# Flow control on the Pool queue's indirect scatters of token rows into the expert regions

A Trainium2 kernel in raw Bass, reviewed for correctness before it was run.

## The reference

~~~python
import numpy as np
import jax
import jax.numpy as jnp
def _softmax(x, axis=-1):
    return jax.nn.softmax(x, axis=axis)
def _gelu(x):
    return jax.nn.gelu(x, approximate=True)
def _silu(x):
    return jax.nn.silu(x)
def _sigmoid(x):
    return jax.nn.sigmoid(x)
def _layernorm(x, axis=-1, eps=1e-05):
    m = jnp.mean(x, axis=axis, keepdims=True)
    v = jnp.var(x, axis=axis, keepdims=True)
    return (x - m) / jnp.sqrt(v + eps)
def _scatter_add(tgt, idx, src, axis=0):
    return tgt.at[idx].add(src)
def _segment_sum(src, seg, n):
    return jax.ops.segment_sum(src, seg, n)
kernel_name = 'mk_flamingo_gated_d1_seqx_r8_892359'
def setup_inputs(seed: int=0):
    np.random.seed(seed)
    _w = jnp.asarray
    def _rec_inputs():
        import jax
        import jax.numpy as jnp
        _rk = jax.random.key(seed)
        x = 0.5 + 0.2887 * jax.random.normal(jax.random.fold_in(_rk, 1), (4, 256, 256), jnp.float32)
        _lenS = 256 - jax.random.randint(jax.random.fold_in(_rk, 7), (4,), 0, max(1, 256 // 4) + 1, jnp.int32)
        _lenS2 = 256 - jax.random.randint(jax.random.fold_in(_rk, 8), (4,), 0, max(1, 256 // 4) + 1, jnp.int32)
        _ctx_512P = jax.random.normal(jax.random.fold_in(_rk, 11), (4, 16, 64), jnp.float32)
        _ctx_512c = jax.random.dirichlet(jax.random.fold_in(_rk, 511), 0.3 * jnp.ones((16,), jnp.float32), (4, 256))
        _ctx_512t = jnp.einsum('bsk,bkd->bsd', _ctx_512c, _ctx_512P)
        _ctx_512t = _ctx_512t * jax.lax.rsqrt(jnp.mean(jnp.square(_ctx_512t)) + 1e-12) * 0.953939
        ctx_512 = 7.22013e-05 + 1.00017 * (_ctx_512t + 0.3 * jax.random.normal(jax.random.fold_in(_rk, 611), (4, 256, 64), jnp.float32))
        _g = jax.random.normal(jax.random.fold_in(_rk, 9001), (2, 1), jnp.float32)
        _g = jnp.sign(_g) * jnp.maximum(jnp.abs(_g), 1.0) + (_g == 0) * 1.0
        g_xattn = _g[0]
        g_ffn = _g[1]
        return (x, ctx_512, g_xattn, g_ffn)
    x, ctx_512, g_xattn, g_ffn = _rec_inputs()
    def _L0_xattn_setup():
        import jax, jax.numpy as jnp
        import numpy as np
        P_ASEM = 0.6
        key = jax.random.key(seed)
        k1, k2, k3 = jax.random.split(key, 3)
        B, N, D = (8, 256, 64)
        x = jax.random.normal(k1, (B, N, D), dtype=jnp.float32)
        adj = jax.random.uniform(k2, (B, N, N), dtype=jnp.float32)
        bound = 1.0 / np.sqrt(2 * D)
        W = jax.random.uniform(k3, (1, 2 * D), dtype=jnp.float32, minval=-bound, maxval=bound)
        b = jnp.zeros((1,), dtype=jnp.float32)
        return {'x': x, 'adj': adj, 'W': W, 'b': b}
    _L0_xattn_all = _L0_xattn_setup()
    _L0_xattn_in = {k: v for k, v in _L0_xattn_all.items() if k in ('W', 'b')}
    del _L0_xattn_all
    def _L0_ffn_setup():
        import jax, jax.numpy as jnp
        import numpy as np
        H = 256
        M = 176
        E = 32
        TOPK = 6
        G = 8
        TOPK_G = 4
        SH = 2
        B, S = (1, 128)
        key = jax.random.key(seed)
        ks = jax.random.split(key, 9)
        sc = 0.02
        return {'x': jax.random.normal(ks[0], (B, S, H), dtype=jnp.float32), 'w_router': jax.random.normal(ks[1], (H, E), dtype=jnp.float32) * sc, 'corr_bias': jax.random.normal(ks[2], (E,), dtype=jnp.float32) * 0.1, 'gate_w': jax.random.normal(ks[3], (E, H, M), dtype=jnp.float32) * sc, 'up_w': jax.random.normal(ks[4], (E, H, M), dtype=jnp.float32) * sc, 'down_w': jax.random.normal(ks[5], (E, M, H), dtype=jnp.float32) * sc, 'sh_gate_w': jax.random.normal(ks[6], (H, M * SH), dtype=jnp.float32) * sc, 'sh_up_w': jax.random.normal(ks[7], (H, M * SH), dtype=jnp.float32) * sc, 'sh_down_w': jax.random.normal(ks[8], (M * SH, H), dtype=jnp.float32) * sc}
    _L0_ffn_all = _L0_ffn_setup()
    _L0_ffn_in = {k: v for k, v in _L0_ffn_all.items() if k in ('w_router', 'corr_bias', 'gate_w', 'up_w', 'down_w', 'sh_gate_w', 'sh_up_w', 'sh_down_w')}
    del _L0_ffn_all
    return {'x': x, 'ctx_512': ctx_512, 'g_xattn': g_xattn, 'g_ffn': g_ffn, 'L0_xattn_W': _L0_xattn_in['W'], 'L0_xattn_b': _L0_xattn_in['b'], 'L0_ffn_w_router': _L0_ffn_in['w_router'], 'L0_ffn_corr_bias': _L0_ffn_in['corr_bias'], 'L0_ffn_gate_w': _L0_ffn_in['gate_w'], 'L0_ffn_up_w': _L0_ffn_in['up_w'], 'L0_ffn_down_w': _L0_ffn_in['down_w'], 'L0_ffn_sh_gate_w': _L0_ffn_in['sh_gate_w'], 'L0_ffn_sh_up_w': _L0_ffn_in['sh_up_w'], 'L0_ffn_sh_down_w': _L0_ffn_in['sh_down_w']}
def reference(x, ctx_512, g_xattn, g_ffn, L0_xattn_W, L0_xattn_b, L0_ffn_w_router, L0_ffn_corr_bias, L0_ffn_gate_w, L0_ffn_up_w, L0_ffn_down_w, L0_ffn_sh_gate_w, L0_ffn_sh_up_w, L0_ffn_sh_down_w):
    import jax
    import jax.numpy as jnp
    def _L0_xattn_ref(x, adj, W, b):
        import jax, jax.numpy as jnp
        import numpy as np
        P_ASEM = 0.6
        D = x.shape[-1]
        Wi = W[:, :D]
        Wj = W[:, D:]
        si = jnp.einsum('bnd,d->bn', x, Wi[0])
        sj = jnp.einsum('bnd,d->bn', x, Wj[0])
        xij = jax.nn.sigmoid(si[:, :, None] + sj[:, None, :] + b[0])
        return P_ASEM * xij + (1.0 - P_ASEM) * adj
    def _L0_ffn_ref(x, w_router, corr_bias, gate_w, up_w, down_w, sh_gate_w, sh_up_w, sh_down_w):
        import jax, jax.numpy as jnp
        import numpy as np
        H = 256
        M = 176
        E = 32
        TOPK = 6
        G = 8
        TOPK_G = 4
        SH = 2
        B, S = (1, 128)
        b, s, h = x.shape
        xf = x.reshape(-1, h)
        T = xf.shape[0]
        logits = xf @ w_router
        scores = jax.nn.sigmoid(logits)
        sfc = scores + corr_bias
        grp = sfc.reshape(T, G, E // G)
        top2, _ = jax.lax.top_k(grp, 2)
        group_scores = top2.sum(-1)
        _, gidx = jax.lax.top_k(group_scores, TOPK_G)
        group_mask = jax.nn.one_hot(gidx, G, dtype=jnp.float32).sum(axis=1) > 0
        score_mask = jnp.repeat(group_mask, E // G, axis=1)
        masked = jnp.where(score_mask, sfc, -jnp.inf)
        _, topk_idx = jax.lax.top_k(masked, TOPK)
        topk_w = jnp.take_along_axis(scores, topk_idx, axis=1)
        combine = jnp.zeros((T, E), dtype=x.dtype).at[jnp.arange(T)[:, None], topk_idx].add(topk_w)
        g = jnp.einsum('th,ehm->etm', xf, gate_w)
        u = jnp.einsum('th,ehm->etm', xf, up_w)
        eo = jnp.einsum('etm,emh->eth', jax.nn.silu(g) * u, down_w)
        routed = jnp.einsum('te,eth->th', combine, eo)
        shared = jax.nn.silu(xf @ sh_gate_w) * (xf @ sh_up_w) @ sh_down_w
        return (routed + shared).reshape(b, s, h)
    x = x + jnp.tanh(g_xattn[0]) * _L0_xattn_ref(ctx_512, _layernorm(x, axis=-1), L0_xattn_W, L0_xattn_b)
    x = x + jnp.tanh(g_ffn[0]) * _L0_ffn_ref(_layernorm(x, axis=-1), L0_ffn_w_router, L0_ffn_corr_bias, L0_ffn_gate_w, L0_ffn_up_w, L0_ffn_down_w, L0_ffn_sh_gate_w, L0_ffn_sh_up_w, L0_ffn_sh_down_w)
    return x
_drawn_inputs = setup_inputs
def setup_inputs(seed=0):
    import zlib
    import numpy as np
    out = dict(_drawn_inputs(seed))
    spreads = {}
    factors = {'L0_ffn_w_router': 4.16,
     'L0_ffn_corr_bias': 3.511,
     'L0_ffn_gate_w': 2.938,
     'L0_ffn_up_w': 2.907,
     'L0_ffn_down_w': 2.915,
     'L0_ffn_sh_gate_w': 2.894,
     'L0_ffn_sh_up_w': 2.829,
     'L0_ffn_sh_down_w': 2.845}
    for name, (base, spread) in spreads.items():
        noise = np.random.default_rng([zlib.crc32(name.encode()), seed]).standard_normal(out[name].shape)
        drawn = base * np.exp(spread * noise) if base else spread * noise
        out[name] = jnp.asarray(drawn.astype(out[name].dtype))
    for name, factor in factors.items():
        out[name] = (out[name] * factor).astype(out[name].dtype)
    return out
~~~

## The kernel before

This version passed the check below.

Parts that the change does not touch are left out, as marked.

~~~python
import math
from contextlib import ExitStack
import concourse.bass as bass
from concourse import mybir
F32 = mybir.dt.float32
BF16 = mybir.dt.bfloat16
I32 = mybir.dt.int32
ALU = mybir.AluOpType
ACT = mybir.ActivationFunctionType
X = mybir.AxisListType.X
P = 128
P_ASEM = 0.6
EPS = 1e-5
TOPK = 6
GROUPS = 8
TOPK_GROUPS = 4
ROUND = 16
XRING = 8
YRING = ROUND
SUMS = 3
ABSENT = -3.0e38
CHOSEN = 3.0e38
BARRED = -1.0e30
def gated_xattn_moe(nc, x, ctx, g_xattn, g_ffn, w_adj, b_adj, w_router, corr_bias, gate_w, up_w, down_w,
                    sh_gate_w, sh_up_w, sh_down_w, out):
    B, N, H = x.shape
    D = ctx.shape[2]
    E, _, M = gate_w.shape
    T = B * N
    J = T // P
    HALVES = N // P
    K = H // P
    I = 2
    MI = M // I
    MS = sh_gate_w.shape[1]
    CHUNKS = [slice(c, min(c + P, MS)) for c in range(0, MS, P)]
    C = len(CHUNKS)
    PER = E // GROUPS
    PAIRS = T * TOPK
    TILES = (PAIRS - E) // P + E
    ROUNDS = -(-TILES // ROUND)
    LEAST = -(-PAIRS // (P * ROUND)) - 1
    ROW = H + E + 1
    PAIR = 2 * T + P
    HOME = PAIR // 4
    GROUP = J // B
    JH = J // 2
    REST = 16 * (J - JH) * TOPK
    BATCH = E // 8
    FETCH = {t: t - XRING + (t > XRING) for t in range(XRING, 2 * ROUND)}
    SEGS = 3
    SOON = E - BATCH
    FLOW = 3
    GUARDS = 8
    AHEAD = 6
    INTO = [s % SUMS for s in range(ROUND - 4)] + [0, 1, 0, 1]
    LEFT = sorted(range(SUMS), key=lambda i: max(s for s in range(ROUND) if INTO[s] == i))
    PLACED = [range(0, GROUP), range(GROUP, JH), range(JH, J)]
    with ExitStack() as stack:
        def sb(name, shape, dt=F32):
            return stack.enter_context(nc.sbuf_tensor(name, shape, dt))
        def bank(name):
            return stack.enter_context(nc.psum_tensor(name, [P, 512], F32))
        def sem(name):
            return stack.enter_context(nc.semaphore(name))
        rows_dram = nc.dram_tensor("rows_dram", [E // 2 * PAIR + P, ROW], F32, kind="Internal").ap()
        sums_dram = [nc.dram_tensor(f"sum{i}_dram", [T + P, H], F32, kind="Internal").ap() for i in range(SUMS)]
# ... lines 68 to 77 left out
        ctxT = xnT[0:D, 0, :]
        xg_own = sb("xg", [P, XRING - JH, ROW])
        xg = [xg_own[:, i, :] for i in range(XRING - JH)] + [rows[:, j, :] for j in range(JH)]
        ident = sb("ident", [P, P])
        before = sb("before", [P, P], BF16)
# ... lines 83 to 110 left out
        best = sb("best", [P, J, 8])
        key = sb("key", [P, J, E + 8 - TOPK])
        mark = sb("mark", [P, J, E + 8 - TOPK])
        chosen = sb("chosen", [P, J, E])
        chosen_b = sb("chosen_b", [P, J, E], BF16)
# ... lines 116 to 133 left out
        tile_of = sb("tile_of", [P, 2])
        tiles = sb("tiles", [2, P], I32)
        low = sb("low", [P, P])
        lean = low
        high = sb("high", [P, P])
        round_at = sb("round_at", [1, ROUNDS - 2])
        round_is = sb("round_is", [1, ROUNDS - 2])
        last_f = sb("last_f", [1, 1])
        last_i = sb("last_i", [1, 1], I32)
        idx = sb("idx", [P, YRING], I32)
        wt = sb("wt", [P, YRING])
        sgate_flat = sgate[:, :, :].rearrange("p k m -> p (k m)")
        sg = sgate_flat[:, 0:2 * M].rearrange("p (a m) -> p a m", a=2)
        h = sgate_flat[:, 2 * M:4 * M].rearrange("p (a m) -> p a m", a=2)
        hT = sup[:, :, :].rearrange("p k m -> p (k m)")[:, 0:4 * P].rearrange("p (a k t) -> p a k t", a=2, k=2)
        xT = sdown[:, :, :].rearrange("p i c -> p (i c)")[:, 0:4 * P].rearrange("p (s k t) -> p s k t", s=2, k=K)
        y = ([xnT[:, k, s * H:(s + 1) * H] for k in range(K) for s in range(T // H)]
             + [w[:, :, :].rearrange("p j e -> p (j e)")[:, 0:H] for w in (scores, chosen, key, mark)]
             + [rows[:, j, 0:H] for j in range(JH, J)])
        ON_ROWS = YRING - (J - JH)
        late = wgu[:, E - BATCH:E, :, :, :].rearrange("p e g k m -> p (e g k m)")
        sh = late[:, 0:2 * C * GROUP * P].rearrange("p (a c t) -> p a c t", a=2, c=C)
        work = late[:, 2 * C * GROUP * P:2 * C * GROUP * P + 4 * H].rearrange("p (a c) -> p a c", a=4)
        ctx_sb = work[:, 0:2, :].rearrange("p a (b d) -> p (a b) d", d=D)
        sig = work
        sfc = comb
        pair = chosen[:, :, :].rearrange("p j e -> p (j e)").rearrange("p (a b) -> p a b", a=4)
        sums = [wgu[:, i * 4:i * 4 + 3, :, :, :].rearrange("p e g k m -> p (e g k m)")[:, 0:J * H].rearrange("p (j c) -> p j c", c=H)
                for i in range(SUMS)]
        pX = [bank(f"pX{i}") for i in range(2)]
        pG = [bank(f"pG{i}") for i in range(2)]
        pH = [bank(f"pH{i}") for i in range(2)]
        pY = [bank(f"pY{i}") for i in range(2)]
        sj_banks = [pG[0], pG[1], pY[0], pY[1]]
        si_banks, warm_bank = pX, pH[1]
        pos_banks = [pH[0][:, 2 * P:4 * P], pH[0], pH[1]]
        count_bank = pH[1][:, 4 * E:6 * E]
        tiles_bank, limit_bank = pH[0][0:2, 0:P], pH[0][:, P:2 * P]
        s_xin = [sem(f"s_xin{b}") for b in range(B)]
        s_ctx, s_wadj, s_gates, s_cb, s_wr, s_shw = (sem(n) for n in
            ("s_ctx", "s_wadj", "s_gates", "s_cb", "s_wr", "s_shw"))
        s_expw = [sem(f"s_expw{i}_{part}") for i in range(8) for part in range(3)]
        s_ready = sem("s_ready")
        s_const, s_clear = sem("s_const"), sem("s_clear")
        s_guard = [sem(f"s_guard{i}") for i in range(GUARDS)]
        s_dve, s_pool, s_table = sem("s_dve"), sem("s_pool"), sem("s_table")
        s_tanh, s_ctxT, s_ctxTc, s_wide, s_sj, s_sib = (sem(n) for n in
            ("s_tanh", "s_ctxT", "s_ctxTc", "s_wide", "s_sj", "s_sib"))
        s_var, s_rstd, s_sig, s_x1 = sem("s_var"), sem("s_rstd"), sem("s_sig"), sem("s_x1")
        s_xn, s_xnT, s_xnTc, s_logit, s_score = (sem(n) for n in ("s_xn", "s_xnT", "s_xnTc", "s_logit", "s_score"))
        s_chosen, s_pos, s_slot, s_tile_of, s_tableT, s_tiles = (sem(n) for n in
            ("s_chosen", "s_pos", "s_slot", "s_tile_of", "s_tableT", "s_tiles"))
        s_scat, s_rest, s_placed = sem("s_scat"), sem("s_rest"), sem("s_placed")
        s_shg, s_shs, s_shh, s_shy, s_shyc = (sem(n) for n in ("s_shg", "s_shs", "s_shh", "s_shy", "s_shyc"))
        s_gu, s_silu, s_h, s_hT, s_hTc, s_y, s_yc = (sem(n) for n in
            ("s_gu", "s_silu", "s_h", "s_hT", "s_hTc", "s_y", "s_yc"))
        s_xT, s_xTc, s_taken = sem("s_xT"), sem("s_xTc"), sem("s_taken")
        s_go, s_passed = sem("s_go"), sem("s_passed")
        s_load = [sem(f"s_load{i}") for i in range(XRING)]
        s_add = [sem(f"s_add{i}") for i in range(YRING)]
        s_sums = [[sem(f"s_sum{i}_{b}") for b in range(B)] for i in range(SUMS)]
        s_fin, s_out = sem("s_fin"), sem("s_out")
        x_rows = x.rearrange("b (h p) c -> p (b h) c", p=P)
        out_rows = out.rearrange("b (h p) c -> p (b h) c", p=P)
        block = stack.enter_context(nc.Block())
        def load_last(eng):
            return eng.value_load(last_i[0:1, 0:1], min_val=LEAST - 1, max_val=ROUNDS - 2) + 1
        def load(eng, t, s, all_placed=False):
            v = eng.value_load(tiles[1:2, bass.ds(t, 1)], min_val=0, max_val=4 * (E // 2 * PAIR - P) + SEGS - 1)
            at = v >> 2
            known = isinstance(t, int)
            if not all_placed:
                eng.wait_ge(s_placed, (v & 3) + 1)
                eng.sem_inc(s_passed, 1)
            if not known or t >= XRING:
                eng.wait_ge(s_xT, t - (XRING - 1))
                if not known:
                    eng.sem_inc(s_passed, 1)
                eng.wait_ge(s_taken, t - (XRING - 1))
                if not known:
                    eng.sem_inc(s_passed, 1)
            eng.dma_start(xg[s % XRING], rows_dram[bass.ds(at, P), :]).then_inc(s_load[s % XRING], 16)
        @block.sync
        def _(sp):
            def weights_there(n):
                sp.wait_ge(s_expw[n], 16)
                if n % 3 == 2:
                    sp.sem_inc(s_ready, BATCH)
            sp.dma_start(ctx_sb, ctx.rearrange("b (h p) d -> p (b h) d", p=P)).then_inc(s_ctx, 16)
            for b in range(B):
                sp.dma_start(xs[:, b * HALVES:(b + 1) * HALVES, :],
                             x_rows[:, b * HALVES:(b + 1) * HALVES, :]).then_inc(s_xin[b], 16)
            sp.dma_start(cb[:, :], corr_bias.partition_broadcast(P)).then_inc(s_cb, 16)
            sp.dma_start(wr[:, :, :], w_router.rearrange("(p k) e -> p k e", k=K)).then_inc(s_wr, 16)
            sp.dma_start(sgate[:, :, :], sh_gate_w.rearrange("(p k) m -> p k m", k=K)).then_inc(s_shw, 16)
            sp.dma_start(sup[:, :, :], sh_up_w.rearrange("(p k) m -> p k m", k=K)).then_inc(s_shw, 16)
            for i, c in enumerate(CHUNKS):
                sp.dma_start(sdown[0:c.stop - c.start, i, :], sh_down_w[c, :]).then_inc(s_shw, 16)
            def weights(i, part):
                n = 3 * i + part
                if n >= FLOW:
                    weights_there(n - FLOW)
                es = slice(i * BATCH, (i + 1) * BATCH)
                if part == 0:
                    sp.dma_start(wd[:, es, :, :].rearrange("p e i c -> p e (i c)"),
                                 down_w[es].rearrange("e (p i) c -> p e (i c)", i=I)).then_inc(s_expw[n], 16)
                else:
                    if i == 7 and part == 1:
                        sp.wait_ge(s_x1, J)
                        sp.wait_ge(s_shy, J)
                    sp.dma_start(wgu[:, es, part - 1, :, :].rearrange("p e k m -> p e (k m)"),
                                 (gate_w, up_w)[part - 1][es].rearrange("e (p k) m -> p e (k m)", k=K)).then_inc(s_expw[n], 16)
            for i in range(AHEAD):
                for part in range(3):
                    weights(i, part)
            sp.wait_ge(s_tiles, 1)
            sp.wait_ge(s_scat, 16 * JH * TOPK)
            for t in range(XRING // 2, XRING):
                load(sp, t, t)
            for i in range(AHEAD, 8):
                for part in range(3):
                    weights(i, part)
            def guard(i):
                es = slice(i * E // 2 // GUARDS, (i + 1) * E // 2 // GUARDS)
                if i >= 2:
                    sp.wait_ge(s_guard[i - 2], 16)
                sp.dma_start(rows_dram[0:E // 2 * PAIR, :].rearrange("(e q) c -> q e c", q=PAIR)[T:T + P, es, :],
                             zeros[:, :].unsqueeze(1).to_broadcast([P, E // 2 // GUARDS, ROW])).then_inc(s_guard[i], 16)
            sp.wait_ge(s_const, 3)
            for n in range(24 - FLOW, 24):
                weights_there(n)
            for i in range(GUARDS):
                guard(i)
            for i in range(GUARDS - 2, GUARDS):
                sp.wait_ge(s_guard[i], 16)
            sp.wait_ge(s_placed, 2)
            sp.sem_inc(s_placed, 1)
            last = load_last(sp)
            with sp.Fori(2, ROUNDS) as i:
                with sp.If(i < last + 1):
                    for s in range(ROUND):
                        load(sp, i * ROUND + s, s, all_placed=True)
            sp.wait_ge(s_gu, last * ROUND + ROUND)
            sp.sem_inc(s_passed, 1)
            for i in LEFT:
                for s in [s for s in range(ROUND) if INTO[s] == i]:
                    sp.wait_ge(s_add[s], (last + 1) * 16)
                    sp.sem_inc(s_passed, 1)
                for b in range(B):
                    js = slice(b * HALVES, (b + 1) * HALVES)
                    sp.dma_start(sums[i][:, js, :],
                                 sums_dram[i][0:T, :].rearrange("(j p) c -> p j c", p=P)[:, js, :]).then_inc(s_sums[i][b], 16)
            for b in range(B):
                sp.wait_ge(s_fin, b + 1)
                sp.dma_start(out_rows[:, b * HALVES:(b + 1) * HALVES, :],
                             xs[:, b * HALVES:(b + 1) * HALVES, :]).then_inc(s_out, 16)
            sp.wait_ge(s_out, 16 * B)
        @block.gpsimd
        def _(pool):
            made = [0]
            def chain(ins):
                made[0] += 1
                ins.then_inc(s_pool, 1)
                pool.wait_ge(s_pool, made[0])
            def number(to, pattern, base, channel):
                n = math.prod(size for _, size in pattern)
                chain(pool.iota(iota_i[0:to.shape[0], 0:n], pattern=pattern, base=base, channel_multiplier=channel))
                chain(pool.tensor_copy(to, iota_i[0:to.shape[0], 0:n]))
            chain(pool.memset(ident[:, :], 0.0))
            pool.affine_select(out=ident[:, :], in_=ident[:, :], compare_op=ALU.not_equal, fill=1.0,
                               base=0, pattern=[[-1, P]], channel_multiplier=1).then_inc(s_const, 1)
            pool.memset(power[:, :], -0.5)
            pool.memset(ones[:, :], 1.0)
            chain(pool.memset(before[:, :], 0.0))
            pool.affine_select(out=before[:, :], in_=before[:, :], compare_op=ALU.is_ge, fill=1.0,
                               base=0, pattern=[[-1, P]], channel_multiplier=1).then_inc(s_const, 1)
            number(part_f[:, :], [[0, 1]], 0, 1)
            number(dump_f[:, :], [[0, 1]], T, 1)
            number(region[:, :], [[PAIR, E // 2], [P + 1, 2]], T, 0)
            number(sign[:, :], [[0, E // 2], [2, 2]], -1, 0)
            number(expert[:, :], [[1, E]], 0, 0)
            number(round_at[:, :], [[ROUND, ROUNDS - 2]], 2 * ROUND, 0)
            chain(pool.iota(iota_i[:, :], pattern=[[1, P]], base=0, channel_multiplier=0))
            chain(pool.memset(zeros[:, :], 0.0))
            pool.iota(rows[:, :, H + E:ROW].bitcast(I32).rearrange("p j o -> p (j o)"), pattern=[[P, J]], base=0,
                      channel_multiplier=1).then_inc(s_const, 1)
            for i, g in enumerate((slice(0, GROUP), slice(GROUP, J))):
                pool.wait_ge(s_var, i + 1)
                pool.tensor_tensor(out=rstd[:, g], in0=rstd[:, g], in1=power[:, g], op=ALU.pow).then_inc(s_rstd, 1)
            def second_rstd(b):
                g = slice(b * GROUP, (b + 1) * GROUP)
                pool.wait_ge(s_var, b + 3)
                pool.tensor_tensor(out=rstd2[:, g], in0=rstd2[:, g], in1=power[:, g], op=ALU.pow).then_inc(s_rstd, 1)
            for b in range(2):
                second_rstd(b)
            for i in range(SUMS):
                pool.dma_start(sums_dram[i].rearrange("(j p) c -> p j c", p=P),
                               zeros[:, 0:H].unsqueeze(1).to_broadcast([P, J + 1, H])).then_inc(s_clear, 16)
            def place(j, k):
                done = s_scat if j < JH else s_rest
                pool.indirect_dma_start(rows_dram[:, :], bass.IndirectOffsetOnAxis(ap=row_i[:, j, k:k + 1], axis=0),
                                        rows[:, j, :], None).then_inc(done, 16)
            def add(t, s, i):
                prior = [n for n in range(-ROUND, s) if INTO[n % ROUND] == INTO[s]][-1]
                if isinstance(t, int) and prior < 0:
                    pool.wait_ge(s_clear, 16 * SUMS)
                else:
                    pool.wait_ge(s_add[prior % ROUND], 16 * i + (16 if prior >= 0 else 0))
                pool.wait_ge(s_yc, t + 1)
                pool.sem_inc(s_go, 1)
                pool.indirect_dma_start(sums_dram[INTO[s]][:, :], bass.IndirectOffsetOnAxis(ap=idx[:, s:s + 1], axis=0),
                                        y[s], None, compute_op=ALU.add).then_inc(s_add[s], 16)
            for j in range(JH):
                pool.wait_ge(s_slot, 1 + [j in js for js in PLACED].index(True))
                for k in range(TOPK):
                    place(j, k)
                    if j == 0 and k in (1, 3):
                        second_rstd(2 + k // 2)
            pool.wait_ge(s_slot, 3)
            pool.sem_inc(s_placed, 1)
            for j in range(JH, J):
                for k in range(TOPK):
                    place(j, k)
            pool.wait_ge(s_rest, REST)
            pool.sem_inc(s_placed, 1)
            for t in range(ROUND):
                add(t, t, 0)
            last = load_last(pool)
            with pool.Fori(1, ROUNDS) as i:
                with pool.If(i < last + 1):
                    for s in range(ROUND):
                        add(i * ROUND + s, s, i)
        @block.scalar
        def _(act):
            for c in range(2):
                act.dma_start(wij[:, c:c + 1], w_adj[:, c * D:(c + 1) * D].rearrange("o d -> d o")).then_inc(s_wadj, 16)
            act.dma_start(gates[:, 0:1], g_xattn.partition_broadcast(P)).then_inc(s_gates, 16)
            act.dma_start(gates[:, 1:2], g_ffn.partition_broadcast(P)).then_inc(s_gates, 16)
            act.dma_start(badj[:, :], b_adj.partition_broadcast(P)).then_inc(s_gates, 16)
            act.wait_ge(s_wadj, 32)
            nc.scalar.activation(tg[0:D, :], wij[:, :], ACT.Silu).then_inc(s_table, 1)
            act.wait_ge(s_table, 1)
            for c in range(2):
                act.wait_ge(s_ctxT, c + 1)
                nc.scalar.activation(ctxT[:, c * 512:(c + 1) * 512], pX[c][0:D, :], ACT.Copy).then_inc(s_ctxTc, 1)
            act.wait_ge(s_gates, 48)
            nc.scalar.activation(tg[:, :], gates[:, :], ACT.Tanh).then_inc(s_tanh, 1)
            def sigmoid(j):
                nc.scalar.activation(xs[:, j, :], xs[:, j, :], ACT.Identity, scale=xa[:, j:j + 1],
                                     bias=xc[:, j:j + 1]).then_inc(s_sig, 1)
                if j % HALVES == 0:
                    act.wait_ge(s_sj, j // HALVES + (2 if j < JH else 3))
                if j >= 4:
                    act.wait_ge(s_x1, j - 3)
                nc.scalar.activation(sig[:, j % 4, :], sj_banks[j // HALVES][:, 0:N], ACT.Tanh,
                                     bias=sib[:, j:j + 1], scale=0.5).then_inc(s_sig, 1)
            def copy_xnT(b):
                for j in range(b * GROUP, (b + 1) * GROUP):
                    act.wait_ge(s_xnT, j + 1)
                    nc.scalar.activation(xnT[:, :, j * P:(j + 1) * P],
                                         pX[j % 2][:, 0:K * P].rearrange("p (k t) -> p k t", k=K),
                                         ACT.Copy).then_inc(s_xnTc, 1)
            def score(b):
                act.wait_ge(s_logit, b + 1)
                nc.scalar.activation(scores[:, b * GROUP:(b + 1) * GROUP, :].rearrange("p j e -> p (j e)"),
                                     pH[b % 2][:, 0:GROUP * E], ACT.Tanh, scale=0.5).then_inc(s_score, 1)
            def shared_silu(u):
                b, c = u // C, u % C
                m = CHUNKS[c].stop - CHUNKS[c].start
                act.wait_ge(s_shg, u + 1)
                if b >= 2:
                    act.wait_ge(s_shy, (b - 1) * GROUP)
                nc.scalar.activation(sh[0:m, b % 2, c, :], pG[u % 2][0:m, 0:GROUP * P], ACT.Silu).then_inc(s_shs, 1)
            for j in range(4):
                if j % GROUP == 0:
                    act.wait_ge(s_sib, j // GROUP + 1)
                sigmoid(j)
            copy_xnT(0)
            sigmoid(4)
            score(0)
            sigmoid(5)
            copy_xnT(1)
            shared_silu(0)
            sigmoid(6)
            score(1)
            sigmoid(7)
            for u in (1, 2, 3):
                shared_silu(u)
            copy_xnT(2)
            score(2)
            shared_silu(4)
            copy_xnT(3)
            score(3)
            for u in range(5, 12):
                shared_silu(u)
            def copy_xT(t, par):
                act.wait_ge(s_xT, t + 1)
                nc.scalar.activation(xT[:, par, :, :].rearrange("p k t -> p (k t)"), pX[par][:, 0:K * P],
                                     ACT.Copy).then_inc(s_xTc, 1)
            def silu(t, par):
                act.wait_ge(s_gu, t + 1)
                nc.scalar.activation(sg[:, par, :], pG[par][:, 0:M], ACT.Silu).then_inc(s_silu, 1)
            def scale_y(t, s, reused, i):
                act.wait_ge(s_y, t + 1)
                act.wait_ge(s_taken, t + 1)
                if reused:
                    act.wait_ge(s_add[s], i * 16)
                if s >= ON_ROWS and not reused:
                    act.wait_ge(s_placed, 2)
                nc.scalar.activation(y[s], pY[s % 2][:, 0:H], ACT.Copy, scale=wt[:, s:s + 1]).then_inc(s_yc, 1)
            act.wait_ge(s_tiles, 1)
            act.wait_ge(s_scat, 16 * JH * TOPK)
            for t in range(XRING // 2):
                load(act, t, t)
            copy_xT(0, 0)
            copy_xT(1, 1)
            silu(0, 0)
            def turn(i, s, left=ROUND, old=2, fetch=()):
                t = i * ROUND + s
                if left > 2:
                    copy_xT(t + 2, s % 2)
                if left > 1:
                    silu(t + 1, (s + 1) % 2)
                for n in fetch:
                    load(act, n, n % ROUND)
                if s:
                    scale_y(t - 1, s - 1, old > 0, i)
                elif old:
                    scale_y(t - 1, ROUND - 1, old > 1, i - 1)
            for i in range(2):
                for s in range(ROUND):
                    turn(i, s, left=2 * ROUND, old=i, fetch=[n for n in FETCH if FETCH[n] == i * ROUND + s])
            last = load_last(act)
            with act.Fori(2, ROUNDS - 1) as i:
                with act.If(i < last):
                    for s in range(ROUND):
                        turn(i, s, left=2 * ROUND)
            for s in range(ROUND):
                turn(last, s, ROUND - s)
            scale_y(last * ROUND + (ROUND - 1), ROUND - 1, True, last)
        @block.tensor
        def _(pe):
            def keep_busy(n):
                for _ in range(n):
                    nc.tensor.matmul(warm_bank[:, 0:P], ident[:, :], ident[:, :], start=True, stop=True)
            pe.wait_ge(s_const, 1)
            keep_busy(6)
            pe.wait_ge(s_ctx, 16)
            for j in range(J):
                ins = nc.tensor.transpose(pX[j // 4][0:D, (j % 4) * P:(j % 4 + 1) * P], ctx_sb[:, j, :], ident[:, :])
                if j % 4 == 3:
                    ins.then_inc(s_ctxT, 1)
            pe.wait_ge(s_wadj, 32)
            pe.wait_ge(s_wide, 1)
            for c in range(2):
                pe.wait_ge(s_ctxTc, c + 1)
                for j in range(c * JH, (c + 1) * JH):
                    ins = nc.tensor.matmul(si_banks[c][:, j:j + 1], ctxT[:, j * P:(j + 1) * P], wij[:, 0:1], start=True, stop=True)
                ins.then_inc(s_sj, 1)
                for b in range(c * B // 2, (c + 1) * B // 2):
                    nc.tensor.matmul(sj_banks[b][:, 0:N], wj_wide[:, :],
                                     ctxT[:, b * N:(b + 1) * N], start=True, stop=True).then_inc(s_sj, 1)
            keep_busy(10)
            def router(b):
                js = range(b * GROUP, (b + 1) * GROUP)
                for j in js:
                    pe.wait_ge(s_xn, j + 1)
                    if j >= 2:
                        pe.wait_ge(s_xnTc, j - 1)
                    for k in range(K):
                        ins = nc.tensor.transpose(pX[j % 2][:, k * P:(k + 1) * P], xn[:, j, :].rearrange("t (p k) -> t k p", k=K)[:, k, :], ident[:, :])
                    ins.then_inc(s_xnT, 1)
                if b >= 2:
                    pe.wait_ge(s_score, b - 1)
                for j in js:
                    pe.wait_ge(s_xnTc, j + 1)
                    for k in range(K):
                        ins = nc.tensor.matmul(pH[b % 2][:, (j % GROUP) * E:(j % GROUP + 1) * E],
                                               xnT[:, k, j * P:(j + 1) * P], wr[:, k, :], start=(k == 0), stop=(k == K - 1))
                ins.then_inc(s_logit, 1)
            def places(b):
                pe.wait_ge(s_chosen, b + 1)
                js = PLACED[b]
                many = len(js)
                mine = chosen_b[:, js.start:js.stop, :]
                place = pos_banks[b][:, 0:many * E]
                nc.tensor.matmul(place, before[:, :], mine.rearrange("p j e -> p (j e)"), start=True, stop=False)
                for j in range(js.start):
                    nc.tensor.matmul(place.rearrange("p (j e) -> p j e", e=E), ones[:, :],
                                     chosen_b[:, j:j + 1, :].to_broadcast([P, many, E]), start=False, stop=False)
                for d in range(1, many):
                    ins = nc.tensor.matmul(pos_banks[b][:, d * E:many * E], ones[:, :],
                                           mine[:, 0:many - d, :].rearrange("p j e -> p (j e)"),
                                           start=False, stop=(d == many - 1))
                if b == 2:
                    for i, blocks in enumerate((JH, J)):
                        for j in range(blocks):
                            ins = nc.tensor.matmul(count_bank[:, i * E:(i + 1) * E], ones[:, :], chosen_b[:, j, :],
                                                   start=(j == 0), stop=(j == blocks - 1))
                ins.then_inc(s_pos, 1)
            def shared_gate_up(u):
# ... lines 535 to 656 left out
        def _(dve):
            made = [0]
            V = nc.vector
# ... lines 660 to 687 left out
            def bias_of_sig(c):
                dve.wait_ge(s_sj, 1 + c * (1 + B // 2))
                V.tensor_scalar(sib[:, c * JH:(c + 1) * JH], si_banks[c][:, c * JH:(c + 1) * JH], badj[:, 0:1], 0.5,
                                ALU.add, ALU.mult).then_inc(s_sib, 1)
            link(measure_x(range(GROUP)))
# ... lines 693 to 772 left out
            def choose_experts(b):
                js = PLACED[b]
                g = slice(js.start, js.stop)
                choose(js, mark, key, E, TOPK)
                V.scalar_tensor_tensor(chosen_b[:, g, :], mark[:, g, 0:E], CHOSEN,
                                       sign[:, :].unsqueeze(1).to_broadcast([P, len(js), E]),
# ... lines 779 to 931 left out
_INS = ['x', 'ctx_512', 'g_xattn', 'g_ffn', 'L0_xattn_W', 'L0_xattn_b', 'L0_ffn_w_router', 'L0_ffn_corr_bias',
        'L0_ffn_gate_w', 'L0_ffn_up_w', 'L0_ffn_down_w', 'L0_ffn_sh_gate_w', 'L0_ffn_sh_up_w', 'L0_ffn_sh_down_w']
_OUTS = [((4, 256, 256), 'float32')]
def kernel(**inputs):
# ... lines 936 to 941 left out
    for name in _INS:
        a = _np.ascontiguousarray(inputs[name])
        arrays[f"in_{name}_dram"] = a
        args.append(nc.dram_tensor(f"in_{name}_dram", a.shape, _mybir.dt.from_np(a.dtype), kind="ExternalInput").ap())
    for i, (shape, dtype) in enumerate(_OUTS):
        dt = _mybir.dt.from_np(_np.dtype(dtype))
        args.append(nc.dram_tensor(f"out_{i}_dram", shape, dt, kind="ExternalOutput").ap())
# ... lines 949 to 953 left out
~~~

## The change

The change bounds how many row scatters the Pool engine has outstanding when it places normalised rows into `rows_dram`. Before each scatter after the first two of a half, Pool waits until the half's completion semaphore shows all but one of the earlier scatters done. About two scatters are then in flight, so the DMA engines stay free for weight loads. Destinations, row contents and the final counts that other engines wait for stay as they were.

~~~diff
--- before.py
+++ after.py
@@ -330,8 +330,11 @@
                 pool.dma_start(sums_dram[i].rearrange("(j p) c -> p j c", p=P),
                                zeros[:, 0:H].unsqueeze(1).to_broadcast([P, J + 1, H])).then_inc(s_clear, 16)
             def place(j, k):
                 done = s_scat if j < JH else s_rest
+                sent = (j % JH) * TOPK + k
+                if sent >= 2:
+                    pool.wait_ge(done, 16 * (sent - 1))
                 pool.indirect_dma_start(rows_dram[:, :], bass.IndirectOffsetOnAxis(ap=row_i[:, j, k:k + 1], axis=0),
                                         rows[:, j, :], None).then_inc(done, 16)
             def add(t, s, i):
                 prior = [n for n in range(-ROUND, s) if INTO[n % ROUND] == INTO[s]][-1]
~~~

## The check

The check is the build for the chip, then a run in the instruction-level simulator with its race detector on. The run must end, and the outputs must be finite and agree with the reference within bounds. The ways it can end:

A. it passes
B. a data race: two accesses to the same memory (SBUF, PSUM or DRAM) that nothing orders, a PSUM bank conflict among them
C. a semaphore race: a wait that different increments can meet, or an increment or clear that is not ordered with a wait and can change what the wait sees
D. deadlock or hang: instructions wait on each other for ever, whether the build finds the cycle, the simulator stops, or the run times out
E. NaN or inf turns up in an output or on the way
F. wrong values: finite, but they differ from the reference by more than the check allows
G. a read of memory that was never written or still holds another tile's data, or an access out of bounds
H. the build refuses the kernel: no space, an operand or instruction that the hardware rules do not allow, or a check of the builder such as low-precision accumulation
I. the chip stops the program with an error

## The review, before the run

**Constants.** T = 4·256 = 1024, J = 8, JH = 4, TOPK = 6. Each half issues 24 scatters. `s_scat` ends at 16·24 = 384, and `s_rest` ends at REST = 16·4·6 = 384.

**Indexing of the new wait.** `sent = (j % JH) * TOPK + k` runs 0..23 in both halves, because j = 4..7 maps to 0..3. Scatters are issued in the same order, so `sent` is the number already issued on `done`. The largest wait is 16·22 = 352, below the 368 increments issued by then. No wait asks for more than has been sent.

**Deadlock.** Pool now stalls inside the loops, so its later work must not be needed by what it waits for.
- The waits are on DMAs already issued, and those wait on nothing.
- `second_rstd(2)` and `second_rstd(3)` run after `place(0, 1)` and `place(0, 3)`. They can come later than before, but only by the time of one or two scatters.
- `pool.wait_ge(s_slot, ...)` depends on the vector engine, not on a later scatter.
- SP and Activation wait for the full `16 * JH * TOPK`, which is still reached.

No cycle is found.

**Data ordering.** Nobody consumes data on the strength of the new waits.
- Early loads use `wait_ge(s_scat, 16 * JH * TOPK)`, which is the whole total.
- The second half uses `pool.wait_ge(s_rest, REST)` before the increment of `s_placed`, also the whole total.
- The source `rows[:, j, :]` and index `row_i[:, j, k:k + 1]` are ready under `s_slot`, as before.
- Reuse of `rows` as `xg` or `y` is still gated by those full counts.

The added waits only remove overlap, so they create no new memory race and change no values.

**What the new waits mean on the semaphore.** This place deserves the least trust: `pool.wait_ge(done, 16 * (sent - 1))`. At `sent = 2` the wait is for 16 while scatters 0 and 1 are both in flight on `s_scat`. Together they can post 32. Sixteen may come from scatter 0 alone, from scatter 1 alone, or as eight from each.

At `sent = 3` the wait is for 32 out of 48 from scatters 0, 1 and 2, none of which is known to be finished. The pattern repeats for 22 waits on `s_scat` and 22 on `s_rest`. Every one of them is below the total that the issued scatters can contribute.

The Trainium skill's page "DMA: Bandwidth & Descriptors" says that a DMA's increments come from engines finishing independently. It says that two DMAs in flight on one semaphore let a later one fill an earlier one's count, and that being on the same queue does not order completions. The threshold therefore does not identify which scatter is done.

**Does the earlier code already do this?** In the visible lines it does not.
- Weight flow control has one semaphore per transfer, `s_expw[n]`, waited at 16 and only then turned into `s_ready`.
- Guards use `s_guard[i - 2]`, one each.
- Loads and adds have `s_load[s % XRING]` and `s_add[s]` per slot.
- Shared DMA semaphores such as `s_gates` (48), `s_wadj` (32), `s_clear` (16·SUMS), `s_scat` and `s_rest` are waited on only at the full total.

The old code thus never needed the checker to accept a partial count over several DMAs in flight. The edit adds 44 such waits. A detector that asks which increments satisfy a wait should report the first, at `place(0, 2)`.

**Other classes.** The change adds no tile, shape, dtype or address, so space, alignment and unwritten reads are as in the passing version. The added instruction is an ordinary Pool wait with constant values, so the build should accept it. The numerics are unchanged.

**What would let it pass.** The detector might treat scatters from one Pool queue as completing in order, or ignore ambiguity in a wait that protects no data. Neither is shown by the code.

Chances: A 19%, B 2%, C 74%, D 2%, E 0.5%, F 0.5%, G 0.5%, H 1%, I 0.5%.

Forecast: C

## The result

The version failed with a semaphore race.

~~~text
SemaphoreRace: Pool (I-831) waits for semaphore $169 s_scat >= 16, which can be met by Pool (I-823) (incremented it to 16) and also by Pool (I-826) (incremented it to 32): on hardware the wait may pass after either.
~~~

## The repair

A later version passed the same check. Against the failing version:

~~~diff
--- before.py
+++ after.py
@@ -242,19 +242,19 @@
                         sp.wait_ge(s_x1, J)
                         sp.wait_ge(s_shy, J)
                     sp.dma_start(wgu[:, es, part - 1, :, :].rearrange("p e k m -> p e (k m)"),
                                  (gate_w, up_w)[part - 1][es].rearrange("e (p k) m -> p e (k m)", k=K)).then_inc(s_expw[n], 16)
             for i in range(AHEAD):
                 for part in range(3):
                     weights(i, part)
             sp.wait_ge(s_tiles, 1)
             sp.wait_ge(s_scat, 16 * JH * TOPK)
-            for t in range(XRING // 2, XRING):
+            for t in range(2, XRING):
                 load(sp, t, t)
             for i in range(AHEAD, 8):
                 for part in range(3):
                     weights(i, part)
             def guard(i):
                 es = slice(i * E // 2 // GUARDS, (i + 1) * E // 2 // GUARDS)
                 if i >= 2:
                     sp.wait_ge(s_guard[i - 2], 16)
                 sp.dma_start(rows_dram[0:E // 2 * PAIR, :].rearrange("(e q) c -> q e c", q=PAIR)[T:T + P, es, :],
@@ -325,21 +325,18 @@
                 pool.wait_ge(s_var, b + 3)
                 pool.tensor_tensor(out=rstd2[:, g], in0=rstd2[:, g], in1=power[:, g], op=ALU.pow).then_inc(s_rstd, 1)
             for b in range(2):
                 second_rstd(b)
             for i in range(SUMS):
                 pool.dma_start(sums_dram[i].rearrange("(j p) c -> p j c", p=P),
                                zeros[:, 0:H].unsqueeze(1).to_broadcast([P, J + 1, H])).then_inc(s_clear, 16)
             def place(j, k):
                 done = s_scat if j < JH else s_rest
-                sent = (j % JH) * TOPK + k
-                if sent >= 2:
-                    pool.wait_ge(done, 16 * (sent - 1))
                 pool.indirect_dma_start(rows_dram[:, :], bass.IndirectOffsetOnAxis(ap=row_i[:, j, k:k + 1], axis=0),
                                         rows[:, j, :], None).then_inc(done, 16)
             def add(t, s, i):
                 prior = [n for n in range(-ROUND, s) if INTO[n % ROUND] == INTO[s]][-1]
                 if isinstance(t, int) and prior < 0:
                     pool.wait_ge(s_clear, 16 * SUMS)
                 else:
                     pool.wait_ge(s_add[prior % ROUND], 16 * i + (16 if prior >= 0 else 0))
                 pool.wait_ge(s_yc, t + 1)
@@ -440,19 +437,19 @@
                 act.wait_ge(s_y, t + 1)
                 act.wait_ge(s_taken, t + 1)
                 if reused:
                     act.wait_ge(s_add[s], i * 16)
                 if s >= ON_ROWS and not reused:
                     act.wait_ge(s_placed, 2)
                 nc.scalar.activation(y[s], pY[s % 2][:, 0:H], ACT.Copy, scale=wt[:, s:s + 1]).then_inc(s_yc, 1)
             act.wait_ge(s_tiles, 1)
             act.wait_ge(s_scat, 16 * JH * TOPK)
-            for t in range(XRING // 2):
+            for t in range(2):
                 load(act, t, t)
             copy_xT(0, 0)
             copy_xT(1, 1)
             silu(0, 0)
             def turn(i, s, left=ROUND, old=2, fetch=()):
                 t = i * ROUND + s
                 if left > 2:
                     copy_xT(t + 2, s % 2)
                 if left > 1:
~~~

## Which parts matter

Each of these was run through the same check:

- only the part of the repair at lines 251 to 251 (from `for t in range(XRING // 2, XRING):`) of the failing version: failed with a semaphore race, as before
- only the part of the repair at lines 334 to 336 (from `sent = (j % JH) * TOPK + k`) of the failing version: passed the check
- only the part of the repair at lines 449 to 449 (from `for t in range(XRING // 2):`) of the failing version: failed with a semaphore race, as before

## Why

**The fault.** The new lines in `place` are:

`sent = (j % JH) * TOPK + k`
`if sent >= 2:`
`pool.wait_ge(done, 16 * (sent - 1))`

For the first half `done` is `s_scat`, and every scatter adds 16 to it on completion. The threshold equals 16 only at `sent = 2`, which is `place(0, 2)`. This is therefore the wait the tool names.

**Order of events.** After its wait on `s_slot`, Pool issues `place(0, 0)` and `place(0, 1)` with no wait on `s_scat` before either. Both can then be in flight on `s_scat`. After `second_rstd(2)`, Pool reaches `wait_ge(s_scat, 16)`.

Only two scatters have been issued on this semaphore by then. The two incrementers in the message, I-823 "incremented it to 16" and I-826 "incremented it to 32", must therefore be `place(0, 0)` and `place(0, 1)`. The tool objects that the wait "can be met by" either of them.

The change reads 16 as "all but one of the earlier scatters done". Nothing orders the two completions, so 16 does not say which scatter it came from.

The same shape recurs. Before scatter `sent`, the issued scatters can post 16·`sent` and the wait asks for 16·(`sent` − 1). For `sent` = 2 to 23 that makes 22 such waits on `s_scat` and 22 on `s_rest`. The tool printed only the first, and whether it would also report the others was not run.

Nothing that was safe before has become unsafe. The consumers still wait for full totals: `sp.wait_ge(s_scat, 16 * JH * TOPK)`, the same line on Activation, and `pool.wait_ge(s_rest, REST)`. A full total can be met only when every scatter is done, so those waits are unambiguous. The kernel before the change had them and passed.

**The repair.** The part that deletes the three lines from `sent = (j % JH) * TOPK + k` passed the check by itself. It returns `place` to the form it had in the earlier passing version.

This removes the race outright and does not merely hide it. The ambiguous waits are gone, and no data depended on them. The price is the throttle: Pool again issues the scatters of a half without bounding how many are outstanding.

The other two parts change `range(XRING // 2, XRING)` to `range(2, XRING)` on SP and `range(XRING // 2)` to `range(2)` on Activation. They move the issue of loads 2 and 3 from Activation to SP. Each of them alone failed with a semaphore race, as before. They have nothing to do with this fault.

**Keeping a throttle.** If a bound of two scatters in flight is wanted, two semaphores per half used in turn would give it. Scatter `sent` would wait for 16·(`sent` // 2) on the semaphore of its own parity, so each semaphore has at most one scatter outstanding. The full-count waits on `s_scat` and `s_rest` would then have to cover both semaphores of a half. This was not run.

**Not settled.** No run shows what the throttle gained or cost in time, or how the tool treats a partial wait that protects no data in other settings. It reported this one.

## On a chip

By the skill page "DMA: Bandwidth & Descriptors", each DMA's sixteen engines post their increments independently, so on a chip the wait can pass with neither earlier scatter known to be complete, and the bound of two in flight need not hold. By the code no data hangs on these waits, since every consumer in the printed lines waits for a full total, so wrong output from this fault is not expected; no run on a chip is shown.

## The review in hindsight

The review forecast C, and the tool confirmed it at the place the review expected: it wrote that a detector "should report the first, at `place(0, 2)`". The deciding step was to set each threshold against what the scatters already issued could post. "At `sent = 2` the wait is for 16 while scatters 0 and 1 are both in flight on `s_scat`. Together they can post 32."

The comparison with the older code supported it. In the visible lines a shared DMA semaphore was waited on only at its full total, or else each transfer in flight had its own semaphore. The new waits were the only partial counts over several transfers in flight in those lines.

The review also kept the data question apart from the semaphore question. It found the full-total waits untouched, which kept the chance of B and F low.

It left open that the detector might ignore a wait that protects no data, or treat scatters from one Pool queue as ordered. The result closes both for this wait. One small slip does not bear on the forecast: `second_rstd(2)` follows `place(0, 1)`, before any of the new waits, so they cannot delay it.

## What to carry to other kernels

When a change adds a wait on a DMA semaphore, compare its threshold with everything the DMAs issued so far on that semaphore can post. If several are in flight and the threshold is below that total, the wait does not say which of them finished, even when all come from one queue. A wait added only for pacing falls under the same rule: this one protected no data and was still reported. To bound the number in flight, give each in-flight slot its own semaphore, as the skill page on DMA advises, and wait on it before the slot is used again, or wait for the total of all DMAs issued on the semaphore before issuing another on it.
